# A change to a kernel

A Trainium2 kernel in raw Bass. Each change is traced through the code before it is run; then its result is given, and at the end why.

## The inputs

From the reference program:

~~~python
kernel_name = 'mk_vit_tower_d2_tok_img768_r4_ec25e6'
~~~

The reference program's inputs, by name, type and shape:

~~~text
x: float32 [16, 3, 96, 96]
L0_tok_ln1_g: float32 [768]
L0_tok_ln1_b: float32 [768]
L0_tok_W: float32 [768, 192]
L0_tok_b: float32 [192]
L0_tok_ln2_g: float32 [192]
L0_tok_ln2_b: float32 [192]
L0_tok_cls_token: float32 [192]
L0_tok_pos_embed: float32 [1, 37, 192]
L0_attn_log_slope: float32 [12]
L0_attn_Wq: float32 [192, 192]
L0_attn_Wk: float32 [192, 192]
L0_attn_Wv: float32 [192, 192]
L0_attn_Wo: float32 [192, 192]
L0_attn_Wg1: float32 [192, 16]
L0_attn_Wg2: float32 [16, 192]
L0_attn_ln_w: float32 [192]
L0_attn_ln_b: float32 [192]
L0_ffn_norm1_w: float32 [192]
L0_ffn_w_qkv: float32 [192, 1152]
L0_ffn_w_out: float32 [768, 192]
L0_ffn_norm2_w: float32 [192]
L0_ffn_w_router: float32 [192, 16]
L0_ffn_w_gate_up: float32 [16, 192, 768]
L0_ffn_w_down: float32 [16, 384, 192]
L1_attn_w_qkv: float32 [576, 192]
L1_attn_g_qkv: float32 [192]
L1_attn_w_proj: float32 [192, 192]
L1_attn_g_proj: float32 [192]
L1_ffn_gate_weight: float32 [8, 192]
L1_ffn_gate_bias: float32 [8]
L1_ffn_w1: float32 [8, 128, 192]
L1_ffn_w2: float32 [8, 192, 128]
L1_ffn_w3: float32 [8, 128, 192]
L1_ffn_sw1: float32 [128, 192]
L1_ffn_sw2: float32 [192, 128]
L1_ffn_sw3: float32 [128, 192]
~~~

## The kernel

This version passes the check below. Parts that the changes do not touch are left out, as marked.

~~~python
from contextlib import ExitStack
import numpy as np
import concourse.bass as bass
from concourse import mybir
ALU = mybir.AluOpType
ACT = mybir.ActivationFunctionType
AX = mybir.AxisListType
F32 = mybir.dt.float32
BF16 = mybir.dt.bfloat16
U32 = mybir.dt.uint32
IMAGES = 16
PATCHES = 36
SEQ = PATCHES + 1
PER_TILE = 3
ROWS = PER_TILE * SEQ
TILES = -(-IMAGES // PER_TILE)
GROUP = 3
# ... lines 18 to 23 stand in the diff
PCH = PD // 128
HEADS = 12
HD1 = E // HEADS
HD2 = 64
KV = 3
REP = HEADS // KV
EXPERTS0, FF0 = 16, 384
EXPERTS1, FF1 = 8, 128
# ... lines 32 to 34 left out
BLOCK = 128
ASSIGNED = 2 * TOKENS
BLOCKS = (ASSIGNED + EXPERTS0 * (BLOCK - 1)) // BLOCK
OVERFLOW = BLOCKS - EXPERTS0
MORE = -(-TOKENS // BLOCK) - 1
SLOTS = BLOCKS * BLOCK
STAGES = {"first": range(EXPERTS0 + 3), "late": range(EXPERTS0 + 3, BLOCKS)}
# ... lines 42 to 46 left out
CONST_AT = {}
# ... lines 48 to 61 left out
def live_cols(g):
    return min(COLS, TOKENS - g * COLS)
# ... lines 64 to 70 left out
def vit_tower(nc, consts, patches, w_patch, ln1_gb, rows_e, pos_rows, cls_rows, slopes, wqk1, wv1, wo1, wg1, wg2,
              norm_cols, wqk2, wv2, wout2, wrouter0, w_gate_up, w_down, w_tern, g_tern, w_gate1, gate_bias,
              w13, w2, out):
    with ExitStack() as ctx:
        S = Semaphores(nc, ctx)
# ... lines 76 to 86 stand in the diff
        wg1_sb = sb("wg1_sb", [KH, 2, KH])
        wg2_sb = sb("wg2_sb", [KH, 3, 128])
        ncol_sb = sb("norm_cols_sb", [KH, 2, 2])
        wqk2_sb = sb("wqk2_sb", [KH, 2, 8, 128])
        wv2_sb = sb("wv2_sb", [KH, 2, E])
# ... lines 92 to 100 stand in the diff
            return c_sb[0:rows, at:at + width]
        ident = const("ident")
        decay = sb("decay", [ROWS, 4, 3, ROWS])
# ... lines 104 to 113 left out
        area_a = sb("area_a", [128, TILES * PD])
        area_b = sb("area_b", [128, PCH * TILES * ROWS])
        area_c = sb("area_c", [128, 8 * TILES * ROWS])
        area_d = sb("area_d", [128, 12 * COLS])
        def part(area, at, rows, pattern, **sizes):
            n = 1
# ... lines 120 to 126 stand in the diff
        stats = sb("stats", [ROWS, TILES, 2, 6])
        mv = sb("mean_var", [ROWS, NORMS, TILES, 2])
        ve = sb("var_eps", [ROWS, NORMS, TILES])
# ... lines 130 to 137 left out
        qk1 = part(area_c, 0, 128, "a m n", a=2, m=3, n=TILES * ROWS)
        v1 = part(area_d, 0, ROWS, "t n", t=TILES, n=E)
        v1_wide = area_d[0:ROWS, 0:TILES * E + HD1]
        g1_t = part(area_d, TILES * E + HD1, KH, "n", n=TILES * ROWS)
        gate1, o1_c = (part(area_a, n * 3 * TILES * ROWS, 128, "m n", m=3, n=TILES * ROWS) for n in range(2))
        o_rows = sb("o_rows", [ROWS, TILES, E])
        PB = 3
        area_e = sb("area_e", [128, 2 * PB * HEADS * ROWS])
# ... lines 146 to 152 stand in the diff
        raw, rsin, rcos = (part(area_d, 4 * n * COLS, 128, "s b n", s=2, b=2, n=COLS) for n in range(3))
        qk2 = part(area_c, 0, 128, "m n", m=8, n=TILES * ROWS)
        v2 = sb("v2", [ROWS, TILES, KV, HD2])
        nmax = sb("nmax", [ROWS, TILES, HEADS])
        rsum = sb("rsum", [ROWS, TILES, HEADS])
# ... lines 158 to 164 left out
        slot_id, slot_tmp, slot_blank, source_u, dest_u = (
            part(area_d, TILES * BLOCK + 4 * TILES * BLOCKS + n * BLOCKS, 128, "n", n=BLOCKS) for n in range(5))
# ... lines 167 to 182 left out
        XB, YB = 4, 3
        xb = part(area_c, 0, 128, "s n", s=XB, n=E)
        xb_t = part(area_c, XB * E, KH, "s c n", s=2, c=2, n=BLOCK)
# ... lines 186 to 193 stand in the diff
            BF16).rearrange("p (k a n) -> p k a n", k=2 * TILES, a=2)
        silu_buf = part(area_c, 0, 128, "s n", s=2, n=TOKENS)
        hid = part(area_c, 2 * TOKENS, 128, "s c n", s=2, c=3, n=TOKENS)
# ... lines 197 to 199 left out
        q_int_t = area_d[0:KH, 4 * COLS:6 * COLS].bitcast(BF16).rearrange("p (c n) -> p c n", c=2)
        qa = y0
        qb = z0
        diag = part(area_d, 6 * COLS + TILES * HEADS * (HD1 + 1) + 32, ROWS, "s n", s=2, n=ROWS)
        dq = area_d[:, 0:TILES * ROWS]
        qk3 = qk1
        v3 = part(area_d, 6 * COLS, ROWS, "t h n", t=TILES, h=HEADS, n=HD1 + 1)
        v3_wide = part(area_d, 6 * COLS, ROWS, "n", n=TILES * HEADS * (HD1 + 1) + 32)
        o3_c = part(area_b, (EXPERTS1 + 1) * E, 128, "s n", s=2, n=COLS)
        o3 = o_rows
        comb1 = rt[5][:, :, 0:EXPERTS1]
# ... lines 211 to 215 left out
        def group_tiles(g):
            return range(g * GROUP, (g + 1) * GROUP)
        def gt(g):
            return slice(g * GROUP, (g + 1) * GROUP)
        def gcols(g, n=COLS):
            return slice(g * COLS, g * COLS + n)
        def on_tiles(ap, n=GROUP):
            return ap.unsqueeze(1).to_broadcast([ap.shape[0], n, ap.shape[1]])
        def along(ap, n):
            return ap.unsqueeze(2).to_broadcast([ap.shape[0], ap.shape[1], n])
        slot_of = {}
        ring = {"uses": 0, "freed": [[] for _ in range(RING)]}
        def take(pe, key, *freed_by):
# ... lines 229 to 231 left out
            ring["freed"][n] = list(freed_by)
            ring["uses"] += 1
            slot_of[key] = psum[n]
# ... lines 235 to 240 stand in the diff
        block = ctx.enter_context(nc.Block())
        @block.tensor
        def _(pe):
            mm, tr = nc.tensor.matmul, nc.tensor.transpose
            def rows_to_columns(src, g, key, ready, *freed_by):
                slot = take(pe, key, *freed_by)
                for c in range(2):
                    for i, t in enumerate(group_tiles(g)):
                        last = tr(slot[0:KH, c, i * ROWS:(i + 1) * ROWS], src[:, t, c * KH:(c + 1) * KH],
                                  ident[0:ROWS, 0:ROWS])
                last.then_inc(S[ready], 1)
            def project_rows(lhs, w, g, key, ready, *freed_by):
                slot = take(pe, key, *freed_by)
                for i, t in enumerate(group_tiles(g)):
                    for c in range(2):
# ... lines 256 to 262 stand in the diff
                    freed = ([("patch_t_dve", u + 1), ("patch_t_act", u + 1)] if g == 0
                             else [("patch_t_act", PCH // 2 + 2 * (u + 1))])
                    slot = take(pe, ("patch_t", g, u), *freed)
                    for b in range(2):
                        c = 2 * u + b
                        for i, t in enumerate(group_tiles(g)):
                            last = tr(slot[:, b, i * ROWS:(i + 1) * ROWS], patch_x[:, t, c * 128:(c + 1) * 128],
                                      ident[0:ROWS, 0:ROWS])
                    last.then_inc(S["patch_turned"], 1)
                pe.wait_ge(S["w_patch_loaded"], 16)
                pe.wait_ge(S["patch_t_dve"], PCH // 2)
                pe.wait_ge(S["patch_t_act"], PCH // 2 + g * PCH)
                slot = take(pe, ("embed", g), ("embed_biased", g + 1))
                for i, t in enumerate(group_tiles(g)):
                    for c in range(PCH):
                        last = mm(by_tile(slot)[:, i, :], patch_t[:, c, tile_cols(t)], wp_sb[:, c, :],
# ... lines 279 to 284 stand in the diff
                pe.wait_ge(S["x_t_ready"], g + 1)
                for m in range(3):
                    slot = take(pe, ("qk1", g, m), ("qk1_silu", 3 * g + m + 1))
                    for b in range(2):
                        for c in range(2):
                            last = mm(slot[:, b, 0:COLS], wqk1_sb[:, c, b, m, :], x_t[:, c, gcols(g)],
# ... lines 291 to 294 left out
                for c in range(2):
                    last = mm(slot[0:KH, 0, 0:COLS], wg1_sb[:, c, :], x_t[:, c, gcols(g)], start=(c == 0), stop=(c == 1))
                last.then_inc(S["g1_done"], 1)
                pe.wait_ge(S["g1_copied"], g + 1)
                for u, parts in enumerate(((0, 1), (2,))):
                    slot = take(pe, ("gate1", g, u), ("gate1_tanh", 2 * g + u + 1))
                    for b, m in enumerate(parts):
                        last = mm(slot[:, b, 0:COLS], wg2_sb[:, m, :], g1_t[:, gcols(g)], start=True, stop=True)
# ... lines 303 to 312 left out
            def decay_values(t):
                slot = take(pe, ("decay_out", t), ("o1_gated", t + 1))
                pe.wait_ge(S["energy_decayed"], 2 * t + 2)
                for m in range(3):
                    for j in range(4):
                        at = t * E + (4 * m + j) * HD1
# ... lines 319 to 331 left out
            for t in range(TILES):
                pe.wait_ge(S["qk1_silu"], 3 * (t // GROUP) + 3)
# ... lines 334 to 355 left out
            for g in range(GROUPS):
                pe.wait_ge(S["x_normed"], 2 + g + 1)
# ... lines 358 to 411 left out
            for t in range(TILES):
                pe.wait_ge(S["qk2_rotated"], 4 * (t // GROUP) + 4)
                pe.wait_ge(S["v2_copied"], t // GROUP + 1)
# ... lines 415 to 424 left out
            for g in range(GROUPS):
                pe.wait_ge(S["x_normed"], 4 + g + 1)
# ... lines 427 to 437 left out
            def feed_down(n, down, pieces, hidden_after):
                for g in range(GROUPS):
                    slot = take(pe, ("down", n, g), ("ff_added", GROUPS * n + g + 1))
                    pe.wait_ge(S["ff_hidden"], hidden_after)
                    for i, t in enumerate(group_tiles(g)):
                        rows = min(ROWS, TOKENS - t * ROWS)
# ... lines 444 to 450 left out
            for t in range(TILES):
                rows = min(ROWS, TOKENS - t * ROWS)
# ... lines 453 to 457 left out
            for k in range(2):
                for t in range(TILES):
                    rows = min(ROWS, TOKENS - t * ROWS)
# ... lines 461 to 467 left out
            def run_blocks(when):
# ... lines 469 to 475 left out
                def block_up(n):
# ... lines 477 to 479 left out
                    for gate_or_up in range(2):
                        for m in range(FF0 // 128):
                            at = gate_or_up * FF0 + m * 128
# ... lines 483 to 519 left out
            def project_ints(g):
# ... lines 521 to 529 left out
                for m in range(3):
                    slot = take(pe, ("qk3", g, m), ("k3_scaled", 3 * g + m + 1), ("q3_copied", 3 * g + m + 1))
                    for b in range(2):
                        for c in range(2):
                            at = b * 384 + m * 128
# ... lines 535 to 551 left out
            def attend3(t):
# ... lines 553 to 556 left out
                for m in range(3):
                    for j in range(4):
                        p = 3 * j + m
                        at = (t * HEADS + 4 * m + j) * (HD1 + 1)
# ... lines 561 to 570 left out
            for t in range(TILES):
                if t == 1:
                    project_ints(1)
                pe.wait_ge(S["k3_scaled"], 3 * (t // GROUP) + 3)
                pe.wait_ge(S["q3_copied"], 3 * (t // GROUP) + 3)
                pe.wait_ge(S["v3_scaled"], t // GROUP + 1)
# ... lines 577 to 596 left out
            pe.wait_ge(S["w_ff1_loaded"], 80)
# ... lines 598 to 601 left out
            for g in range(GROUPS):
                pe.wait_ge(S["x_normed"], 6 + g + 1)
                rows_to_columns(xn, g, ("x4_t", g), "x_turned", ("x_t_ready", 4 + g + 1))
                if not shared:
                    shared = [take(pe, ("ff", 0, part), ("ff_silu" if part == 0 else "ff_hidden", 1)) for part in range(2)]
                pe.wait_ge(S["x_t_ready"], 4 + g + 1)
                for part in range(2):
                    for c in range(2):
                        last = mm(shared[part][:, g, 0:live_cols(g)], w13(0)(c, part), x_t[:, c, gcols(g, live_cols(g))],
# ... lines 611 to 615 left out
            for n in range(1, EXPERTS1 + 2):
                if n <= EXPERTS1:
                    feed_up(n, w13(n), x_t)
                feed_down(n - 1, w2_sb[:, order[n - 1]].unsqueeze(1), 1, n)
        @block.sync
# ... lines 621 to 635 stand in the diff
            load(wg1_sb[:], wg1, "w_attn1_loaded")
            load(wg2_sb[:], wg2, "w_attn1_loaded")
            load(ncol_sb[:], norm_cols, "norm_cols_loaded")
            load(wqk2_sb[:], wqk2.rearrange("(c p) m n -> p c m n", p=KH), "w_attn2_loaded")
            load(wv2_sb[:], wv2.rearrange("(c p) n -> p c n", p=KH), "w_attn2_loaded")
# ... lines 641 to 649 stand in the diff
                if n < len(STAGES[when]):
                    if n >= UP_SLOTS:
                        sp.wait_ge(S[f"{when}_up"], 2 * (n - UP_SLOTS + 1))
                    load(wgu_sb[:, n % UP_SLOTS], w_gate_up[expert_of(STAGES[when][n])].rearrange("(c p) n -> p c n", p=KH),
                         f"{when}_up_loaded{n % UP_SLOTS}")
            def load_down(when, n):
                if n < len(STAGES[when]):
                    if n >= DOWN_SLOTS:
                        sp.wait_ge(S[f"{when}_down"], n - DOWN_SLOTS + 1)
                    load(wdn_sb[:, n % DOWN_SLOTS], w_down[expert_of(STAGES[when][n])].rearrange("(c p) n -> p c n", p=128),
# ... lines 660 to 664 left out
            def stream_blocks(when):
                for n in range(len(STAGES[when])):
                    load_up(when, n + UP_SLOTS)
# ... lines 668 to 677 stand in the diff
            stream_blocks("first")
            for n in range(YB):
                sp.wait_ge(S[f"first_stored{n}"], 16 * len(STAGES["first"][n::YB]))
            with sp.If(late):
                first_weights("late")
                stream_blocks("late")
# ... lines 684 to 706 stand in the diff
                pool.wait_ge(S["norm_var"], nth(norm, g))
                nc.gpsimd.tensor_tensor(rstd[:, norm, gt(g)], ve[:, norm, gt(g)], half_neg[:, gt(g)],
                                        ALU.pow).then_inc(S["norm_rstd"], 1)
# ... lines 710 to 717 left out
            pool.wait_ge(S["rows_loaded"], 48)
            pool.wait_ge(S["consts_loaded"], 16)
            patch_row = const("is_patch", ROWS)
            nc.gpsimd.tensor_tensor(gm_rows[:], re_sb[:, 1, :], patch_row.to_broadcast([ROWS, E]), ALU.mult)
            nc.gpsimd.tensor_tensor(add_rows[:], re_sb[:, 2, :], patch_row.to_broadcast([ROWS, E]),
                                    ALU.mult).then_inc(S["embed_rows"], 1)
            pool.wait_ge(S["embed_rows"], 1)
            nc.gpsimd.tensor_tensor(add_rows[:], add_rows[:], pos_sb[:], ALU.add).then_inc(S["embed_rows"], 1)
            pool.wait_ge(S["embed_rows"], 2)
            nc.gpsimd.tensor_tensor(add_rows[:], add_rows[:], cls_sb[:], ALU.add).then_inc(S["embed_rows"], 1)
            nc.gpsimd.tensor_copy(causal_bf[:], const("causal", ROWS))
            nc.gpsimd.tensor_copy(block_bf[:], const("block", ROWS))
            nc.gpsimd.tensor_copy(before_bf[:], const("before"))
            nc.gpsimd.tensor_copy(ident_bf[:], ident).then_inc(S["masks_made"], 1)
# ... lines 732 to 760 left out
            def route_blocks(when):
                blocks = STAGES[when]
                def gather(n):
                    if n < len(blocks):
                        if n >= XB:
                            pool.wait_ge(S[f"{when}_turned"], n - XB + 1)
                        nc.gpsimd.indirect_dma_start(
                            xb[:, n % XB, :], None, xs_dram,
# ... lines 769 to 772 left out
                for n in range(len(blocks)):
                    gather(n + XB)
                    pool.wait_ge(S[f"{when}_out"], n + 1)
# ... lines 776 to 782 stand in the diff
            with pool.If(late):
                route_blocks("late")
# ... lines 785 to 790 left out
        def _(act):
            fn = nc.scalar.activation
            act.wait_ge(S["ln1_loaded"], 16)
            for g in range(GROUPS):
                for u in range(PCH // 2):
                    act.wait_ge(S["patch_turned"], 3 * g + u + 1)
                    for b in ((1,) if g == 0 else (0, 1)):
                        c = 2 * u + b
                        fn(patch_t[:, c, gcols(g)], slot_of[("patch_t", g, u)][:, b, 0:COLS], ACT.Identity,
                           scale=ln1_sb[:, 0, c:c + 1], bias=ln1_sb[:, 1, c:c + 1]).then_inc(S["patch_t_act"], 1)
            act.wait_ge(S["consts_loaded"], 16)
            act.wait_ge(S["slopes_loaded"], 16)
# ... lines 803 to 805 left out
            def columns(key, turned, n, g, dst, ready):
                act.wait_ge(S[turned], n)
                fn(dst[:, :, gcols(g)], slot_of[key][0:KH, :, 0:COLS], ACT.Copy).then_inc(S[ready], 1)
            for g in range(GROUPS):
                columns(("x0_t", g), "x_turned", g + 1, g, x_t, "x_t_ready")
                for m in range(3):
                    act.wait_ge(S["qk1_done"], 3 * g + m + 1)
                    fn(qk1[:, :, m, gcols(g)], slot_of[("qk1", g, m)][:, :, 0:COLS], ACT.Silu).then_inc(S["qk1_silu"], 1)
# ... lines 814 to 816 left out
                fn(g1_t[:, gcols(g)], slot_of[("g1", g)][0:KH, 0, 0:COLS], ACT.Copy).then_inc(S["g1_copied"], 1)
# ... lines 818 to 822 left out
            for g in range(GROUPS):
# ... lines 824 to 828 left out
                for u in range(4):
# ... lines 830 to 834 left out
                    fn(raw[:, n % 2], slot_of[("qk2", g, u)][:, :, 0:COLS], ACT.Copy).then_inc(S["qk2_raw"], 1)
# ... lines 836 to 840 left out
            def exps(n, unit, heads, src):
# ... lines 842 to 844 left out
                for i in range(heads):
                    at = 8 * unit + i
# ... lines 847 to 920 left out
            def scales_and_queries(g):
                int_columns(g, g)
                act.wait_ge(S["dq_done"], 3 * g + 3)
                fn(dq[:, gcols(g)], slot_of[("dq", g)][:, 0, 0:COLS], ACT.Copy).then_inc(S["dq_ready"], 1)
                for m in range(3):
                    act.wait_ge(S["qk3_done"], 3 * g + m + 1)
                    fn(qk3[:, 0, m, gcols(g)], slot_of[("qk3", g, m)][:, 0, 0:COLS], ACT.Copy).then_inc(S["q3_copied"], 1)
            def columns3(t):
# ... lines 929 to 931 left out
                fn(o3_c[:, t % 2, :], slot_of[("attend3", t)][:, 0, 0:COLS], ACT.Copy).then_inc(S["o3_columns"], 1)
# ... lines 933 to 952 left out
            for g in range(GROUPS):
                act.wait_ge(S["logits1_done"], g + 1)
                fn(lg[:, gt(g), 0:EXPERTS1], by_tile(slot_of[("logits1", g)], EXPERTS1),
# ... lines 956 to 961 stand in the diff
            link = {"n": 0}
            def after(ins):
# ... lines 964 to 966 left out
            def statistics(norm, g, src, square=False, pieces=1, rms=None, plain=True, begun=0):
                width = src.shape[2] // pieces
                for i, t in enumerate(group_tiles(g)):
# ... lines 970 to 974 left out
                for t in group_tiles(g):
# ... lines 976 to 997 left out
            dve.wait_ge(S["patch_loaded0"], 16 * GROUP)
            statistics(LN_PATCH, 0, patch_x[:, gt(0), :], pieces=2)
            dve.wait_ge(S["patch_loaded1"], 16 * GROUP)
            for p in range(2):
                v.bn_stats(stats[:, GROUP, p, :], patch_x[:, GROUP, p * PD // 2:(p + 1) * PD // 2])
            normalise(LN_PATCH, 0, patch_x[:, gt(0), :], patch_x[:, gt(0), :]).then_inc(S["patch_normed"], 1)
            statistics(LN_PATCH, 1, patch_x[:, gt(1), :], pieces=2, begun=1)
            normalise(LN_PATCH, 1, patch_x[:, gt(1), :], patch_x[:, gt(1), :]).then_inc(S["patch_normed"], 1)
# ... lines 1006 to 1012 left out
            dve.wait_ge(S["rows_loaded"], 48)
            for g in range(GROUPS):
# ... lines 1015 to 1026 left out
                normalise(LN_H0, g, xn[:, gt(g), :], h[0][:, gt(g), :]).then_inc(S["x_normed"], 1)
# ... lines 1028 to 1030 left out
            v.tensor_tensor(flat, flat, on_tiles(keep, HEADS), ALU.mult).then_inc(S["decay_ready"], 1)
            dve.wait_ge(S["decay_ready"], 1)
            def gated(t):
                dve.wait_ge(S["decay_out_done"], t + 1)
                dve.wait_ge(S["gate1_tanh"], 2 * (t // GROUP) + 2)
# ... lines 1036 to 1059 left out
            def gqa_rows(g):
                normalise(LN_H1, g, xn[:, gt(g), :], h[1][:, gt(g), :], rms=RMS_GQA).then_inc(S["x_normed"], 1)
# ... lines 1062 to 1099 left out
            def negative_max(n, unit, src, per):
                dve.wait_ge(S["score_done"], 2 * n + unit + 1)
                at = (8 if n < TILES else 6) * unit
# ... lines 1103 to 1126 left out
            for g in range(GROUPS):
# ... lines 1128 to 1132 left out
                normalise(RMS_MOE, g, xr[:, gt(g), 0:E], hh[:, gt(g), :], centre=False).then_inc(S["x_normed"], 1)
# ... lines 1134 to 1178 left out
            after(v.tensor_scalar(slot_tile[:, 0, :], slot_12, (BLOCK - 1) / 2, 1.0 / BLOCK, ALU.subtract, ALU.mult))
            after(v.tensor_scalar(slot_tile[:, 0, :], slot_tile[:, 0, :], MAGIC, None, ALU.add))
            after(v.tensor_scalar(slot_tile[:, 1, :], slot_tile[:, 0, :], MAGIC, float(BLOCK), ALU.subtract, ALU.mult))
            v.tensor_tensor(slot_tile[:, 2, :], slot_12, slot_tile[:, 1, :], ALU.subtract)
            def spread(ap, n):
                return ap.unsqueeze(2).to_broadcast([ROWS, 2 * TILES, n])
            after(v.tensor_tensor(in_block[:], on_tiles(const("block_at", ROWS), 2 * TILES),
                                  spread(slot_tile[:, 1, :], BLOCKS), ALU.is_equal))
            v.tensor_tensor(at_position[:], on_tiles(const("position", ROWS), 2 * TILES),
                            spread(slot_tile[:, 2, :], BLOCK), ALU.is_equal)
            v.tensor_tensor(block_id[:, :, 0, :], in_block[:], spread(const("id_high", ROWS), BLOCKS), ALU.mult)
            v.tensor_tensor(block_id[:, :, 1, :], in_block[:], spread(const("id_low", ROWS), BLOCKS),
                            ALU.mult).then_inc(S["slots_found"], 1)
            dve.wait_ge(S["slot_ids_done"], 1)
# ... lines 1193 to 1199 stand in the diff
            v.scalar_tensor_tensor(dest_u[:], slot_id[:], 1.0, slot_blank[:], ALU.subtract,
                                   ALU.add).then_inc(S["slots_ready"], 1)
            dve.wait_ge(S["router_exp"], 1)
# ... lines 1203 to 1206 left out
            dve.wait_ge(S["g_tern_loaded"], 16)
# ... lines 1208 to 1223 left out
            def run_blocks(when):
                blocks = STAGES[when]
                for n in range(len(blocks) + 1):
                    if n < len(blocks):
# ... lines 1228 to 1231 left out
                        v.tensor_tensor(hid_t[:, n % 2].rearrange("p c n -> p (c n)"), sb_silu[:, n % 2, :],
                                        slot_of[(when, "up", n)][:, 1, 0:3 * BLOCK], ALU.mult).then_inc(S[f"{when}_hidden"], 1)
# ... lines 1234 to 1255 left out
            def add_expert(n, dst, weight):
                for g in range(GROUPS):
                    dve.wait_ge(S["ff_down"], GROUPS * n + g + 1)
                    for i, t in enumerate(group_tiles(g)):
                        rows = min(ROWS, TOKENS - t * ROWS)
                        last = v.scalar_tensor_tensor(dst[0:rows, t, :], by_tile(slot_of[("down", n, g)], rows=rows)[:, i, :],
                                                      weight(t, rows), dst[0:rows, t, :], ALU.mult, ALU.add)
                    last.then_inc(S["ff_added"], 1)
            def gained(g, norm, src, gain, centre):
                for i, t in enumerate(group_tiles(g)):
                    if centre:
                        last = v.scalar_tensor_tensor(qa[:, t, :], src[:, i, :], mv[:, norm, t, 0:1], gt_sb[:, gain, :],
                                                      ALU.subtract, ALU.mult)
                    else:
                        last = v.tensor_tensor(qa[:, t, :], src[:, i, :], gt_sb[:, gain, :], ALU.mult)
                after(last)
                return v.tensor_reduce(amax[:, gt(g), 0:1], qa[:, gt(g), :], AX.X, ALU.max, apply_absolute_value=True)
            def quantise(g, n, scale):
# ... lines 1274 to 1279 left out
                for t in group_tiles(g):
                    last = v.tensor_scalar(qb[:, t, :], qa[:, t, :], amax[:, t, 2:3], 127.0, ALU.mult, ALU.min)
                after(last)
# ... lines 1283 to 1289 stand in the diff
                        last = v.scalar_tensor_tensor(h[2][0:rows, t, :], yg[0:rows, k, t, :], pair_w[0:rows, k, t:t + 1],
                                                      h[2][0:rows, t, :], ALU.mult, ALU.add)
# ... lines 1292 to 1294 left out
            def quantised_rows(g):
# ... lines 1296 to 1298 left out
                for t in group_tiles(g):
                    if t >= 2:
                        dve.wait_ge(S["dq_done"], t - 1)
                    v.tensor_scalar(diag[:, t % 2, :], ident[0:ROWS, 0:ROWS], amax[:, t, 3:4], None,
# ... lines 1303 to 1373 left out
            normalise(LN_H3, 0, xn[:, gt(0), :], h[3][:, gt(0), :]).then_inc(S["x_normed"], 1)
            h3_rows(1)
            normalise(LN_H3, 1, xn[:, gt(1), :], h[3][:, gt(1), :]).then_inc(S["x_normed"], 1)
            hidden(0, 0, 0)
            dve.wait_ge(S["w_ff1_loaded"], 80)
# ... lines 1379 to 1409 left out
            for n in range(1, EXPERTS1 + 2):
# ... lines 1411 to 1414 left out
                else:
                    dve.wait_ge(S["ff_added"], GROUPS * (n - 1))
                    add_expert(n - 1, h[3], lambda t, rows: comb1[0:rows, t, n - 2:n - 1])
def constants():
    c = np.zeros((128, CONST_WIDTH), np.float32)
    def put(name, value):
        at, width = CONST_AT[name]
        c[:value.shape[0], at:at + width] = value.reshape(value.shape[0], width)
    put("ident", np.eye(128))
    n = np.arange(128)
    put("swap", np.eye(128)[n ^ 1])
    r = np.arange(ROWS)
    same = r[:, None] // SEQ == r[None, :] // SEQ
    back = r[:, None] - r[None, :]
    put("causal", np.where(same & (back >= 0), 0.0, MASKED))
    put("block", np.where(same, 0.0, MASKED))
    put("ahead", np.where(same & (back <= 0), -back, 0))
    put("keep", 0.5 * (same & (back <= 0)))
    put("is_patch", (r % SEQ > 0).astype(np.float32)[:, None])
    put("before", np.triu(np.ones((128, 128)), 1))
    e = np.arange(EXPERTS0)
    put("is_one", np.ones((128, EXPERTS0)))
    put("own_slot", np.broadcast_to(BLOCK * e, (128, EXPERTS0)))
    put("over_slot", np.broadcast_to(BLOCK * (EXPERTS0 - 1 - e), (128, EXPERTS0)))
    put("steps", np.broadcast_to(BLOCK * (1 + np.arange(MORE)), (128, MORE)))
# ... lines 1440 to 1450 stand in the diff
    sign = np.where(n % 2 == 0, -1.0, 1.0)[:, None]
    share = np.array([HD2 ** -0.5, 1.0])[None, :, None]
    put("cos", np.cos(angle)[:, None, :] * share)
    put("sin", (sign * np.sin(angle))[:, None, :] * share)
    return c
_OUT = (IMAGES, SEQ, E)
def kernel(**inputs):
# ... lines 1458 to 1460 left out
    x = a["x"].reshape(IMAGES, 3, 6, 16, 6, 16).transpose(0, 2, 4, 1, 3, 5).reshape(IMAGES, PATCHES, PD)
    patches = np.zeros((TILES * PER_TILE, SEQ, PD), np.float32)
    patches[:IMAGES, 1:] = x
    def channels_first(w):
        return w.reshape(16, 16, 3, -1).transpose(2, 0, 1, 3).reshape(PD, -1)
    ln1 = np.stack([channels_first(a["L0_tok_ln1_g"])[:, 0], channels_first(a["L0_tok_ln1_b"])[:, 0]])
# ... lines 1467 to 1472 stand in the diff
        return p.reshape(w.shape[0], 3, 128)
    qkv2 = a["L0_ffn_w_qkv"].reshape(E, HEADS + 2 * KV, HD2)
    pair_heads = [(0, 4), (1, 5), (2, 6), (3, 7), (8, 9), (10, 11), (12, 13), (14, 14)]
    wqk2 = np.stack([np.concatenate([qkv2[:, p], qkv2[:, q]], axis=1) for p, q in pair_heads], axis=1)
    row_heads = [0, 4, 1, 5, 2, 6, 3, 7, 8, 9, 10, 11]
# ... lines 1478 to 1490 stand in the diff
        "wg1": np.pad(a["L0_attn_Wg1"], ((0, 0), (0, KH - 16))).reshape(2, KH, KH).transpose(1, 0, 2),
        "wg2": np.pad(padded_heads(a["L0_attn_Wg2"]), ((0, KH - 16), (0, 0), (0, 0))),
        "norm_cols": np.stack([a["L0_ffn_norm1_w"], a["L0_ffn_norm2_w"]]).reshape(2, 2, KH).transpose(2, 1, 0),
        "wqk2": wqk2,
        "wv2": qkv2[:, HEADS + KV:].reshape(E, E),
        "wout2": a["L0_ffn_w_out"].reshape(HEADS, HD2, E)[row_heads].reshape(HEADS * HD2, E),
        "wrouter0": a["L0_ffn_w_router"],
        "w_gate_up": a["L0_ffn_w_gate_up"],
# ... lines 1499 to 1507 stand in the diff
    }
    nc = _bacc.Bacc("TRN2", target_bir_lowering=False, num_devices=1)
    args = []
    for name, value in arrays.items():
        arrays[name] = value = np.ascontiguousarray(value)
        args.append(nc.dram_tensor(name, value.shape, mybir.dt.from_np(value.dtype), kind="ExternalInput").ap())
    out = nc.dram_tensor("out", (TOKENS, E), F32, kind="ExternalOutput").ap()
    vit_tower(nc, *args, out)
    r = _run(nc, [arrays], core_ids=[0])
    return r.results[0]["out"].reshape(_OUT)
~~~

## The check

Each version is built for the chip and then run in the instruction-level simulator with its race detector on. The run must end, and the outputs must be finite and agree with the reference within bounds. A version can fail by a data race, a semaphore race, a deadlock, NaN or inf, wrong values, a read of memory that it has not written, or a refusal by the build. The simulator fills memory that was never written with NaN and refuses most reads of bytes that still belong to an earlier tile.

## Change 1, to the kernel above

~~~diff
--- before.py
+++ after.py
@@ -18,6 +18,8 @@
 GROUPS = TILES // GROUP
 COLS = GROUP * ROWS
 TOKENS = IMAGES * SEQ
+PITCH = 112
+PADDED = TILES * PITCH
 E = 192
 KH = E // 2
 PD = 768
@@ -76,11 +78,13 @@
         def sb(name, shape, dt=F32):
             return ctx.enter_context(nc.sbuf_tensor(name, shape, dt))
         c_sb = sb("consts_sb", [128, CONST_WIDTH])
-        xs_dram = nc.dram_tensor("xs_dram", (TOKENS, E), F32, kind="Internal").ap()
-        ys_dram = nc.dram_tensor("ys_dram", (2 * TOKENS + SLOTS, E), F32, kind="Internal").ap()
+        xs_dram = nc.dram_tensor("xs_dram", (PADDED, E), F32, kind="Internal").ap()
+        ys_dram = nc.dram_tensor("ys_dram", (2 * PADDED + SLOTS, E), F32, kind="Internal").ap()
         ln1_sb = sb("ln1_gb_sb", [128, 2, PCH])
-        re_sb = sb("rows_e_sb", [ROWS, 5, E])
-        slope_sb = sb("slope_sb", [ROWS, HEADS])
+        re_all = sb("rows_e_sb", [PITCH, 5, E])
+        re_sb = re_all[0:ROWS]
+        slope_all = sb("slope_sb", [PITCH, HEADS])
+        slope_sb = slope_all[0:ROWS]
         wqk1_sb = sb("wqk1_sb", [KH, 2, 2, 3, 128])
         wv1_sb = sb("wv1_sb", [KH, 2, E])
         wo1_sb = sb("wo1_sb", [128, 3, E])
@@ -92,9 +96,11 @@
         wout2_sb = sb("wout2_sb", [128, 6, E])
         wr0_sb = sb("wr0_sb", [KH, 2, EXPERTS0])
         wt_sb = sb("w_tern_sb", [KH, 2, 5 * E + E])
-        gt_sb = sb("g_tern_sb", [ROWS, 2, E])
+        gt_all = sb("g_tern_sb", [PITCH, 2, E])
+        gt_sb = gt_all[0:ROWS]
         wr1_sb = sb("wr1_sb", [KH, 2, EXPERTS1])
-        gb_sb = sb("gate_bias_sb", [ROWS, EXPERTS1])
+        gb_all = sb("gate_bias_sb", [PITCH, EXPERTS1])
+        gb_sb = gb_all[0:ROWS]
         UP_SLOTS, DOWN_SLOTS = 3, 4
         def const(name, rows=128):
             at, width = CONST_AT[name]
@@ -120,7 +126,8 @@
             for size in sizes.values():
                 n *= size
             return area[0:rows, at:at + n].rearrange(f"rows ({pattern}) -> rows {pattern}", **sizes)
-        patch_x = part(area_a, 0, ROWS, "t n", t=TILES, n=PD)
+        patch_all = part(area_a, 0, PITCH, "t n", t=TILES, n=PD)
+        patch_x = patch_all[0:ROWS]
         w13_sb = part(area_a, 0, KH, "c e n", c=2, e=EXPERTS1 + 1, n=2 * FF1)
         patch_t = part(area_b, 0, 128, "c n", c=PCH, n=TILES * ROWS)
         w2_sb = part(area_b, 0, FF1, "e n", e=EXPERTS1 + 1, n=E)
@@ -146,7 +153,9 @@
         p_buf = part(area_e, 0, ROWS, "s p n", s=PB, p=HEADS, n=ROWS)
         pt_buf = part(area_e, PB * HEADS * ROWS, ROWS, "s p n", s=PB, p=HEADS, n=ROWS)
         wp_sb = part(area_e, 0, 128, "c n", c=PCH, n=E)
-        pos_sb, cls_sb, gm_rows, add_rows = (area_e[0:ROWS, (PCH + n) * E:(PCH + n + 1) * E] for n in range(4))
+        pos_all, cls_all = (area_e[0:PITCH, (PCH + n) * E:(PCH + n + 1) * E] for n in range(2))
+        pos_sb, cls_sb = pos_all[0:ROWS], cls_all[0:ROWS]
+        gm_rows, add_rows = (area_e[0:ROWS, (PCH + n) * E:(PCH + n + 1) * E] for n in (2, 3))
         wgu_sb = part(area_e, 0, KH, "s c n", s=UP_SLOTS, c=2, n=2 * FF0)
         wdn_sb = part(area_e, UP_SLOTS * 4 * FF0, 128, "s c n", s=DOWN_SLOTS, c=3, n=E)
         x2 = y0
@@ -186,8 +195,10 @@
         sb_silu = part(area_c, XB * E + 512, 128, "s n", s=2, n=FF0)
         hid_t = part(area_c, XB * E + 512 + 2 * FF0, 128, "s c n", s=2, c=3, n=BLOCK)
         yb = part(area_c, XB * E + 512 + 4 * FF0, 128, "s n", s=YB, n=E)
-        yg = part(area_c, 8 * TILES * ROWS - 2 * TILES * E, ROWS, "k t n", k=2, t=TILES, n=E)
-        xr = part(area_d, 2 * TILES * E, ROWS, "t n", t=TILES, n=E)
+        yg_all = part(area_c, 8 * TILES * ROWS - 2 * TILES * E, PITCH, "k t n", k=2, t=TILES, n=E)
+        yg = yg_all[0:ROWS]
+        xr_all = part(area_d, 2 * TILES * E, PITCH, "t n", t=TILES, n=E)
+        xr = xr_all[0:ROWS]
         at_position = area_d[0:ROWS, 0:TILES * BLOCK].bitcast(BF16).rearrange("p (k n) -> p k n", k=2 * TILES)
         in_block = part(area_d, TILES * BLOCK, ROWS, "k n", k=2 * TILES, n=BLOCKS)
         block_id = area_d[0:ROWS, TILES * BLOCK + 2 * TILES * BLOCKS:TILES * BLOCK + 4 * TILES * BLOCKS].bitcast(
@@ -235,6 +246,11 @@
             return psum[n]
         def nth(norm, g):
             return NORM_ORDER.index((norm, g)) + 1
+        WHOLE = [min(GROUP, TOKENS // ROWS - g * GROUP) for g in range(GROUPS)]
+        WHOLE_ROWS = TOKENS // ROWS * ROWS
+        def whole_tiles(g):
+            at = g * COLS
+            return out[at:at + WHOLE[g] * ROWS, :].rearrange("(t p) n -> p t n", p=ROWS)
         def late_needed(engine):
             used = engine.value_load(used_u[0:1, 0:1], min_val=0, max_val=OVERFLOW)
             return used > len(STAGES["first"]) - EXPERTS0
@@ -256,7 +272,7 @@
                         last = mm(by_tile(slot, w.shape[2])[:, i, :], lhs[:, c, tile_cols(t)], w[:, c, :],
                                   start=(c == 0), stop=(c == 1))
                 last.then_inc(S[ready], 1)
-            pe.wait_ge(S["consts_loaded"], 16)
+            pe.wait_ge(S["ident_loaded"], 16)
             for g in range(GROUPS):
                 pe.wait_ge(S["patch_normed"], g + 1)
                 for u in range(PCH // 2):
@@ -279,6 +295,7 @@
                                   start=(c == 0), stop=(c == PCH - 1))
                 last.then_inc(S["embed_done"], 1)
             pe.wait_ge(S["w_attn1_loaded"], 80)
+            pe.wait_ge(S["consts_loaded"], 16)
             for g in range(GROUPS):
                 pe.wait_ge(S["x_normed"], g + 1)
                 rows_to_columns(xn, g, ("x0_t", g), "x_turned", ("x_t_ready", g + 1))
@@ -621,15 +638,18 @@
         def _(sp):
             def load(dst, src, sem):
                 sp.dma_start(dst, src).then_inc(S[sem], 16)
-            for t in range(TILES):
-                load(patch_x[:, t, :], patches[t], f"patch_loaded{t // GROUP}")
-            load(c_sb[:], consts, "consts_loaded")
+            for t in group_tiles(0):
+                load(patch_all[:, t, :], patches[t], "patch_loaded0")
+            load(ident, consts[:, 0:128], "ident_loaded")
             load(ln1_sb[:], ln1_gb, "ln1_loaded")
+            for t in group_tiles(1):
+                load(patch_all[:, t, :], patches[t], "patch_loaded1")
             load(wp_sb[:], w_patch.rearrange("(c p) e -> p c e", p=128), "w_patch_loaded")
-            load(re_sb[:], rows_e.unsqueeze(0).to_broadcast([ROWS, 5, E]), "rows_loaded")
-            load(pos_sb[:], pos_rows, "rows_loaded")
-            load(cls_sb[:], cls_rows, "rows_loaded")
-            load(slope_sb[:], slopes.unsqueeze(0).to_broadcast([ROWS, HEADS]), "slopes_loaded")
+            load(re_all[:], rows_e, "rows_loaded")
+            load(pos_all, pos_rows, "rows_loaded")
+            load(cls_all, cls_rows, "rows_loaded")
+            load(c_sb[:, 128:], consts[:, 128:], "consts_loaded")
+            load(slope_all[:], slopes, "slopes_loaded")
             load(wqk1_sb[:], wqk1.rearrange("(c p) a m n -> p c a m n", p=KH), "w_attn1_loaded")
             load(wv1_sb[:], wv1.rearrange("(c p) n -> p c n", p=KH), "w_attn1_loaded")
             load(wo1_sb[:], wo1, "w_attn1_loaded")
@@ -641,9 +661,9 @@
             load(wout2_sb[:], wout2.rearrange("(c p) n -> p c n", p=128), "w_attn2_loaded")
             load(wr0_sb[:], wrouter0.rearrange("(c p) n -> p c n", p=KH), "w_attn2_loaded")
             load(wt_sb[:], w_tern.rearrange("(c p) n -> p c n", p=KH), "w_tern_loaded")
-            load(gt_sb[:], g_tern.unsqueeze(0).to_broadcast([ROWS, 2, E]), "g_tern_loaded")
+            load(gt_all[:], g_tern, "g_tern_loaded")
             load(wr1_sb[:], w_gate1.rearrange("(c p) n -> p c n", p=KH), "w_ff1_loaded")
-            load(gb_sb[:], gate_bias.unsqueeze(0).to_broadcast([ROWS, EXPERTS1]), "w_ff1_loaded")
+            load(gb_all[:], gate_bias, "w_ff1_loaded")
             def expert_of(b):
                 return b if b < EXPERTS0 else overflow_expert[b - EXPERTS0]
             def load_up(when, n):
@@ -668,10 +688,10 @@
                     load_down(when, n + UP_SLOTS)
             sp.wait_ge(S["attended"], TILES)
             first_weights("first")
-            for t in range(TILES):
-                rows = min(ROWS, TOKENS - t * ROWS)
-                sp.wait_ge(S["x_normed"], 4 + t // GROUP + 1)
-                sp.dma_start(xs_dram[t * ROWS:t * ROWS + rows, :], xr[0:rows, t, :]).then_inc(S["rows_out"], 16)
+            for g in range(GROUPS):
+                sp.wait_ge(S["x_normed"], 4 + g + 1)
+                rows = xs_dram[g * GROUP * PITCH:(g + 1) * GROUP * PITCH, :]
+                sp.dma_start(rows.rearrange("(t p) n -> p t n", p=PITCH), xr_all[:, gt(g), :]).then_inc(S["rows_out"], 16)
             sp.wait_ge(S["slots_ready"], 1)
             late = late_needed(sp)
             overflow_expert = [sp.value_load(over_u[0:1, n:n + 1], min_val=0, max_val=EXPERTS0 - 1) for n in range(OVERFLOW)]
@@ -684,23 +704,18 @@
                 for n in range(YB):
                     sp.wait_ge(S[f"late_stored{n}"], 16 * len(STAGES["late"][n::YB]))
             for g in range(GROUPS):
-                whole = [t for t in group_tiles(g) if (t + 1) * ROWS <= TOKENS]
                 for k in range(2):
-                    at = k * TOKENS + whole[0] * ROWS
-                    load(yg[:, k, whole[0]:whole[-1] + 1, :],
-                         ys_dram[at:at + len(whole) * ROWS, :].rearrange("(t p) n -> p t n", p=ROWS), f"tokens_back{g}")
-                    if len(whole) < GROUP:
-                        rows = TOKENS - (whole[-1] + 1) * ROWS
-                        load(yg[0:rows, k, whole[-1] + 1, :], ys_dram[(k + 1) * TOKENS - rows:(k + 1) * TOKENS, :],
-                             f"tokens_back{g}")
+                    at = k * PADDED + g * GROUP * PITCH
+                    load(yg_all[:, k, gt(g), :],
+                         ys_dram[at:at + GROUP * PITCH, :].rearrange("(t p) n -> p t n", p=PITCH), f"tokens_back{g}")
             for c in range(2):
                 load(w13_sb[:, c], w13.rearrange("e (c p) n -> c p e n", p=KH)[c], "w_ff1_loaded")
             load(w2_sb[:], w2.rearrange("e p n -> p e n"), "w_ff1_loaded")
-            for t in range(TILES):
-                rows = min(ROWS, TOKENS - t * ROWS)
-                sp.wait_ge(S["ff_added"], GROUPS * (EXPERTS1 + 1) - (GROUPS - 1 - t // GROUP))
-                sp.dma_start(out[t * ROWS:t * ROWS + rows, :], h[3][0:rows, t, :]).then_inc(S["stored"], 16)
-            sp.wait_ge(S["stored"], 16 * TILES)
+            for g in range(GROUPS):
+                sp.wait_ge(S["ff_added"], GROUPS * (EXPERTS1 + 1) - (GROUPS - 1 - g))
+                for p, q in ((0, 96), (96, ROWS)):
+                    sp.dma_start(whole_tiles(g)[p:q], h[3][p:q, g * GROUP:g * GROUP + WHOLE[g], :]).then_inc(S["stored"], 16)
+            sp.wait_ge(S["stored"], 16 * (2 * GROUPS + 2))
         @block.gpsimd
         def _(pool):
             def power(norm, g):
@@ -776,7 +791,7 @@
                     nc.gpsimd.indirect_dma_start(
                         ys_dram, bass.IndirectOffsetOnAxis(ap=dest_u[:, blocks[n]:blocks[n] + 1], axis=0),
                         yb[:, n % YB, :], None).then_inc(S[f"{when}_stored{n % YB}"], 16)
-            pool.wait_ge(S["rows_out"], 16 * TILES)
+            pool.wait_ge(S["rows_out"], 16 * GROUPS)
             pool.wait_ge(S["slots_ready"], 1)
             late = late_needed(pool)
             route_blocks("first")
@@ -956,6 +971,10 @@
                    ACT.Sigmoid).then_inc(S["logits1_sigmoid"], 1)
             for n in range(1, EXPERTS1 + 1):
                 silu(n)
+            act.wait_ge(S["ff_added"], GROUPS * (EXPERTS1 + 1))
+            rest = out[WHOLE_ROWS:TOKENS, :]
+            for p, q in ((0, 32), (32, TOKENS - WHOLE_ROWS)):
+                act.dma_start(rest[p:q], h[3][p:q, TILES - 1, :]).then_inc(S["stored"], 16)
         @block.vector
         def _(dve):
             v = nc.vector
@@ -1193,7 +1212,7 @@
             ids = slot_of["slot_ids"]
             after(v.tensor_copy(slot_tmp[:], ids[:, 0, BLOCKS:2 * BLOCKS]))
             after(v.tensor_tensor(slot_id[:], ids[:, 0, 0:BLOCKS], slot_tmp[:], ALU.add))
-            v.tensor_scalar(slot_tmp[:], slot_id[:], TOKENS + 0.5, float(TOKENS), ALU.is_gt, ALU.mult)
+            v.tensor_scalar(slot_tmp[:], slot_id[:], PADDED + 0.5, float(PADDED), ALU.is_gt, ALU.mult)
             after(v.scalar_tensor_tensor(slot_blank[:], slot_id[:], 0.5, const("spare"), ALU.is_lt, ALU.mult))
             after(v.scalar_tensor_tensor(slot_tmp[:], slot_id[:], 1.0, slot_tmp[:], ALU.subtract, ALU.subtract))
             v.tensor_scalar(source_u[:], slot_tmp[:], 0.0, None, ALU.max)
@@ -1283,7 +1302,7 @@
                 after(v.tensor_scalar(qb[:, gt(g), :], qb[:, gt(g), :], -128.0, MAGIC, ALU.max, ALU.add))
                 v.tensor_scalar(q_int[:, gt(g), :], qb[:, gt(g), :], MAGIC, None, ALU.subtract).then_inc(S["quantised"], 1)
             def h2_rows(g):
-                dve.wait_ge(S[f"tokens_back{g}"], 32 if g == 0 else 64)
+                dve.wait_ge(S[f"tokens_back{g}"], 32)
                 for k in range(2):
                     for t in group_tiles(g):
                         rows = min(ROWS, TOKENS - t * ROWS)
@@ -1440,11 +1459,11 @@
     put("block_no", np.broadcast_to(np.arange(OVERFLOW), (128, OVERFLOW)))
     put("position", np.broadcast_to(np.arange(BLOCK), (128, BLOCK)))
     put("block_at", np.broadcast_to(BLOCK * np.arange(BLOCKS), (128, BLOCKS)))
-    ids = 1 + TOKENS * np.arange(2)[None, :, None] + ROWS * np.arange(TILES)[None, None, :] + n[:, None, None]
+    ids = 1 + PADDED * np.arange(2)[None, :, None] + PITCH * np.arange(TILES)[None, None, :] + n[:, None, None]
     ids = ids.reshape(128, 2 * TILES)
     put("id_high", ids // 8 * 8)
     put("id_low", ids % 8)
-    put("spare", 1 + 2 * TOKENS + BLOCK * np.arange(BLOCKS)[None, :] + n[:, None])
+    put("spare", 1 + 2 * PADDED + BLOCK * np.arange(BLOCKS)[None, :] + n[:, None])
     put("iota", np.broadcast_to(np.arange(EXPERTS0, dtype=np.float32), (128, EXPERTS0)))
     inverse = (1.0 / np.float32(10000.0) ** (np.arange(0, HD2, 2, dtype=np.float32) / np.float32(HD2))).astype(np.float32)
     angle = np.arange(SEQ, dtype=np.float32)[None, :] * inverse[(n % HD2) // 2][:, None]
@@ -1467,6 +1486,8 @@
     pos = a["L0_tok_pos_embed"][0]
     cls_rows = np.zeros((PER_TILE, SEQ, E), np.float32)
     cls_rows[:, 0] = a["L0_tok_cls_token"]
+    def on_rows(w):
+        return np.broadcast_to(w, (PITCH,) + w.shape)
     def padded_heads(w):
         p = np.zeros((w.shape[0], HEADS, 32), np.float32)
         p[:, :, :HD1] = w.reshape(w.shape[0], HEADS, HD1)
@@ -1478,13 +1499,14 @@
     qkv3 = a["L1_attn_w_qkv"].T
     arrays = {
         "consts": constants(),
-        "patches": patches.reshape(TILES, ROWS, PD),
+        "patches": np.pad(patches.reshape(TILES, ROWS, PD), ((0, 0), (0, PITCH - ROWS), (0, 0))),
         "w_patch": channels_first(a["L0_tok_W"]),
         "ln1_gb": ln1.reshape(2, PCH, 128).transpose(2, 0, 1),
-        "rows_e": np.stack([a["L0_tok_b"], a["L0_tok_ln2_g"], a["L0_tok_ln2_b"], a["L0_attn_ln_w"], a["L0_attn_ln_b"]]),
-        "pos_rows": np.concatenate([pos] * PER_TILE),
-        "cls_rows": cls_rows.reshape(ROWS, E),
-        "slopes": a["L0_attn_log_slope"],
+        "rows_e": on_rows(np.stack([a["L0_tok_b"], a["L0_tok_ln2_g"], a["L0_tok_ln2_b"], a["L0_attn_ln_w"],
+                                    a["L0_attn_ln_b"]])),
+        "pos_rows": np.pad(np.concatenate([pos] * PER_TILE), ((0, PITCH - ROWS), (0, 0))),
+        "cls_rows": np.pad(cls_rows.reshape(ROWS, E), ((0, PITCH - ROWS), (0, 0))),
+        "slopes": on_rows(a["L0_attn_log_slope"]),
         "wqk1": np.stack([padded_heads(a["L0_attn_Wq"]), padded_heads(a["L0_attn_Wk"])], axis=1),
         "wv1": a["L0_attn_Wv"],
         "wo1": padded_heads(a["L0_attn_Wo"].T).transpose(2, 1, 0),
@@ -1499,9 +1521,9 @@
         "w_down": a["L0_ffn_w_down"],
         "w_tern": np.concatenate([padded_heads(qkv3[:, :E]).reshape(E, 384), padded_heads(qkv3[:, E:2 * E]).reshape(E, 384),
                                   qkv3[:, 2 * E:], a["L1_attn_w_proj"].T], axis=1),
-        "g_tern": np.stack([a["L1_attn_g_qkv"], a["L1_attn_g_proj"]]),
+        "g_tern": on_rows(np.stack([a["L1_attn_g_qkv"], a["L1_attn_g_proj"]])),
         "w_gate1": a["L1_ffn_gate_weight"].T,
-        "gate_bias": a["L1_ffn_gate_bias"],
+        "gate_bias": on_rows(a["L1_ffn_gate_bias"]),
         "w13": np.concatenate([np.concatenate([a["L1_ffn_w1"], a["L1_ffn_sw1"][None]]).transpose(0, 2, 1),
                                np.concatenate([a["L1_ffn_w3"], a["L1_ffn_sw3"][None]]).transpose(0, 2, 1)], axis=2),
         "w2": np.concatenate([a["L1_ffn_w2"], a["L1_ffn_sw2"][None]]).transpose(0, 2, 1),
~~~

### Trace

1. The diff, in order, with no judgement.
   - PITCH = 112 and PADDED = 6·112 = 672. `xs_dram` becomes 672 rows and `ys_dram` 1344 + SLOTS.
   - `re_all`, `slope_all`, `gt_all`, `gb_all`, `patch_all`, `pos_all`, `cls_all`, `yg_all` and `xr_all` have 112 partitions. The old names are slices of 111.
   - `WHOLE`, `WHOLE_ROWS` and `whole_tiles` are added.
   - PE waits on the new semaphore `ident_loaded`, and on `consts_loaded` later.
   - The sync queue splits `c_sb` into columns 0:128 and 128:, reorders the loads, and loads 112-row host arrays.
   - Two `rows_out` DMAs, two `tokens_back` loads per group, and stores cut at partition 96. ACT issues the last two stores.
   - The Pool wait is 16·GROUPS, and the `h2_rows` wait is 32.
   - Slot arithmetic and the constants `ids` and `spare` use PADDED and PITCH. The host arrays are padded.

2. Sizes: ROWS = 111, TILES = 6, GROUPS = 2, COLS = 333, TOKENS = 592. Tile 5 has 592 − 555 = 37 live rows. BLOCKS = (1184 + 2032)//128 = 25 and SLOTS = 3200.

3. Do the slot ids still decode? `ids` = 1 + 672k + 112t + p. The largest live k = 0 id is 1 + 560 + 36 = 597. The smallest k = 1 id is 673, above 672.5, and decodes to row 0. The largest live id is 1270, so its source is 1270 − 1 − 672 = 597. `id_high` is a multiple of 8 stored as BF16; at p = 110 it stays at or below 1343, under 8·256, so it is exact. An empty slot gives source max(−1, 0) = 0 and dest spare − 1, from 1344 to 1344 + 3199 = 4543. `ys_dram` has 4544 rows. This closes.

4. Who writes partition 111 of `xr_all` before the DMA to `xs_dram` reads it? `normalise(RMS_MOE, g, xr[:, gt(g), 0:E], ...)` writes 111 partitions only. `xr_all` is `area_d` columns 2304 to 3456. Earlier, `raw, rsin, rcos` cover columns 0 to 3996 on 128 partitions: `rsin` is 1332 to 2664 and `rcos` 2664 to 3996. The writes into `rsin` and `rcos` are in left-out lines, though the names and the `qk2_rotated` counts imply full use. The row is stale data; `source_u` never addresses p = 111, so it has no effect on values. The later normalisation depends on attention, which waits on `qk2_rotated`, so order holds.

5. Waits for those DMAs. `rows_out` gets 2 DMAs, 32, and Pool waits 16·2 = 32. `tokens_back0` and `tokens_back1` each get two loads, 32, and `h2_rows` waits 32 for both. Both close.

6. What does the `ys_dram` load read? For k = 0, g = 0 it is rows 0 to 335, including 111, 223 and 335. For g = 1 it also takes 560 + 37 = 597 to 671. The scatter writes live ids and spare rows from 1344 up, so these rows are never written. They land in `yg_all` partition 111 and in tile 5 rows 37 and above. `h2_rows` computes `yg[0:rows, k, t, :]` with rows = 37 at t = 5 and 111 elsewhere, so no printed compute line reads them. Later 128-partition users of `area_c`, `qk3` and `hid`, write before they read. The values do not reach the output; the transfer itself still copies DRAM bytes that nothing wrote. That is a real exposure, met late in the run.

7. Overlap of `yg_all` (3024 to 5328) with `yb` (2816 to 3392, 128 partitions): the sync engine waits for every `first_stored` and, under the condition, `late_stored`. The extra partition rides on the same ordering. Closed.

8. Stores. WHOLE = [min(3, 5), min(3, 2)] = [3, 2]. g = 0 stores `out` rows 0 to 332 and g = 1 rows 333 to 554, each cut into partitions 0:96 and 96:111. ACT stores 555 to 591 as 0:32 and 32:37. `stored` gets 4 + 2 = 6 DMAs, 96, and the wait is 16·(2·2 + 2) = 96. DVE raises `ff_added` 2·9 = 18 times; ACT waits 18, the sync engine 17 then 18. DMAs from ACT are legal HWDGE. Closed.

9. Wider loads: `patch_all` loads 48 per group and the wait is `16 * GROUP` = 48. `rows_loaded` gets three, 48. The host arrays have 112 rows. `area_e` pos and cls stay at columns 1152 and 1344. SBUF per partition does not grow, since fewer partitions still reserve all 128. Closed.

10. The constants split. `load(ident, consts[:, 0:128], "ident_loaded")` now writes the identity, and `load(c_sb[:, 128:], consts[:, 128:], "consts_loaded")` the rest. That ident sits at column 0 rests on a left-out table; it is put first. Each reader of ident must be ordered behind the load that raises `ident_loaded`. PE waits on it before the first transpose. DVE's `diag` read comes after chains through PE, so it is ordered.

11. Pool: `pool.wait_ge(S["rows_loaded"], 48)`, `pool.wait_ge(S["consts_loaded"], 16)`, then `nc.gpsimd.tensor_copy(ident_bf[:], ident).then_inc(S["masks_made"], 1)`. The diff adds no Pool wait on `ident_loaded`. Does another wait carry it? `embed_rows` is Pool's own. A patch-norm `norm_var` depends on DVE, which of the loads waits on `patch_loaded0` and `patch_loaded1` only. A path through `patch_turned` or `embed_done` would carry it, but the embedding's normalisation on DVE comes after these rows are needed, and no printed Pool line before the copy has one. Lines 710 to 717 are left out.

12. Does queue order help? The Trainium skill's DMA page says completion is not FIFO per issuing engine, and that a reader of a DMA's data should rest on that DMA's semaphore. The same page says a semaphore increment is strongly ordered behind earlier writes from that SDMA engine. Both loads span 128 partitions, so k = 16 each, and on silicon the full `consts_loaded` would follow ident's writes. That correction weakens the hardware hazard. A detector that takes order only from the semaphore waited on sees ident's write and Pool's read unordered.

13. Weighing. Counts, slot ids and stores close. Two exposures remain: Pool's ident read under the wrong semaphore, met early and on every schedule, and the load of unwritten `ys_dram` rows, met later and unused by compute. The first ranks above the second. The forecast is a data race on the ident columns of `c_sb`, with real doubt because strongly ordered increments may be credited.

Verdict before the run: it fails with a data race (chance of passing: 42 in 100).

### Result

The version produced NaN or inf.

~~~text
NonfiniteError: ys_dram has 576 nan elements, 0.8928571428571428%
~~~

## Trying a fix

Step 6 found this fault. The 576 NaN elements are 3 rows of 192, and 0.8928571428571428% makes the access 336 rows: the load for k = 0, g = 0, with rows 111, 223 and 335 unwritten. Filling all padding before the scatters keeps the 112-row loads.

~~~diff
--- before.py
+++ after.py
@@ -689,4 +689,10 @@
             sp.wait_ge(S["attended"], TILES)
             first_weights("first")
+            padding = ys_dram[0:2 * PADDED, :].rearrange("(k t p) n -> k t p n", k=2, t=TILES)
+            live = TOKENS - WHOLE_ROWS
+            for k in range(2):
+                sp.dma_start(padding[k, :, ROWS, :], patches[:, ROWS, 0:E]).then_inc(S["rows_out"], 16)
+                sp.dma_start(padding[k, TILES - 1, live:ROWS, :],
+                             patches[TILES - 1, live:ROWS, 0:E]).then_inc(S["rows_out"], 16)
             for g in range(GROUPS):
                 sp.wait_ge(S["x_normed"], 4 + g + 1)
@@ -792,5 +798,5 @@
                         ys_dram, bass.IndirectOffsetOnAxis(ap=dest_u[:, blocks[n]:blocks[n] + 1], axis=0),
                         yb[:, n % YB, :], None).then_inc(S[f"{when}_stored{n % YB}"], 16)
-            pool.wait_ge(S["rows_out"], 16 * GROUPS)
+            pool.wait_ge(S["rows_out"], 16 * (GROUPS + 4))
             pool.wait_ge(S["slots_ready"], 1)
             late = late_needed(pool)
~~~

Four copies of zero input rows fill row 111 of every tile and rows 37 to 110 of tile 5, for both k. Six DMAs raise rows_out to 96, which Pool awaits before any scatter, so fill, scatter and load are ordered. Risks are the DRAM-to-DRAM patterns and a race on ident, if the detector reports it only later; the run got past Pool's ident copy without one. A pass is likely. Chance of passing: 82 in 100.

The patched version passed the check.

The run confirms that the filled rows satisfy the check, though not on a chip. The patch only quiets it: `h2_rows` never used those rows. Pool's larger `rows_out` wait also orders the fill before scatters to disjoint rows, more than needed, since only the loads back need the fill. The counts do not single out k = 0, as the k = 1 load has the same. Pool's `ident` copy still lacks a wait on `ident_loaded`.

## Why change 1 failed

The rule comes from the check: a DMA may not read DRAM bytes that nothing wrote, even if no later instruction uses them. Before the change, the loads took only live rows at a pitch of `ROWS`, with a separate load for the partial tile. On a chip the unfilled rows would hold arbitrary bytes, which `h2_rows` slices away with `yg[0:rows, k, t, :]`.

The trace in hindsight. Step 6 reached the exact load and its unwritten rows and called them a real exposure, but noted that no compute line reads them, and step 13 ranked them second for that reason. The stated check already says that unwritten memory holds NaN and that a read of it fails, and the load's source view contains those rows, so this failure could be foreseen with its element count.

Step 13 ranked the `ident` read from step 11 first and called it met "on every schedule". Step 12 had just weakened it: both loads span 128 partitions, so k = 16, and the Trainium skill's DMA page says that a semaphore increment lands after every earlier write from that SDMA engine, across its queues. Step 11 itself noted unprinted Pool lines, so a race was never established. The patched version keeps the same loads and the same Pool copy, and its race detector reported nothing; that pass settles nothing about the chip. Step 3 also has a slip: the largest live id is 1 + 672 + 560 + 36 = 1269, with source 596, not 1270 and 597; its conclusion that the ids decode still holds.

To carry over. When rows in a DRAM scratch are padded to a rounder pitch so that one DMA can move them, list every row of the load's source view and find its writer. Under this checker an unwritten padding row fails at the DMA, even where compute slices it away.
